# A change to a kernel

A Trainium2 kernel in raw Bass. Each change is traced through the code before it is run; then its result is given, and at the end why.

## The inputs

From the reference program:

~~~python
kernel_name = 'mk_decoder_postln_d1_seqx_r4_c12c78'
~~~

The reference program's inputs, by name, type and shape:

~~~text
x: float32 [16, 112, 256]
ctx_768: float32 [16, 375, 192]
L0_attn_Wq: float32 [256, 256]
L0_attn_Wk: float32 [256, 256]
L0_attn_Wv: float32 [256, 256]
L0_attn_Wfc: float32 [256, 256]
L0_attn_bfc: float32 [256]
L0_attn_gamma: float32 [256]
L0_attn_beta: float32 [256]
L0_xattn_Wq: float32 [256, 256]
L0_xattn_bq: float32 [256]
L0_xattn_Wk: float32 [192, 256]
L0_xattn_bk: float32 [256]
L0_xattn_Wv: float32 [192, 256]
L0_xattn_bv: float32 [256]
L0_xattn_Wo: float32 [256, 256]
L0_xattn_bo: float32 [256]
L0_ffn_w_gate: float32 [704, 256]
L0_ffn_w_up: float32 [704, 256]
L0_ffn_w_down: float32 [256, 704]
~~~

## The kernel

This version passes the check below. Parts that the changes do not touch are left out, as marked.

~~~python
from contextlib import ExitStack
import concourse.bass as bass
from concourse import mybir
F32 = mybir.dt.float32
BF16 = mybir.dt.bfloat16
U32 = mybir.dt.uint32
I32 = mybir.dt.int32
ALU = mybir.AluOpType
ACT = mybir.ActivationFunctionType
X = mybir.AxisListType.X
B, N, D = 16, 112, 256
NK, DC = 375, 192
H, HD = 16, 16
FF, BLK = 704, 16
KC, KP = 3, 125
DK = D // 128
CK = DC // 2
WP, WJ = 88, 8
FT = [(c * 128, min(128, FF - c * 128)) for c in range((FF + 127) // 128)]
TERMS = [(0, 3), (1, 2), (2, 1)]
ROWS = 16 * sum(n for _, n in TERMS)
SHIFT = 3
CLAMP = 10000.0
# ... lines 24 to 35 stand in the diff
    def next(self):
        self.n += 1
        return self.base + self.n
def decoder_layer(nc, x, ctx_in, Wq, Wk, Wv, Wfc, bfc, gamma, beta, xWq, xbq, xWk, xbk, xWv, xbv, xWo, xbo,
                  w_gate, w_up, w_down, out):
    ctx = ExitStack()
    with ctx:
        def sb(name, shape, dt=F32):
            return ctx.enter_context(nc.sbuf_tensor(name, shape, dt))
        credited = []
        def sem(name, credit=0):
            made = ctx.enter_context(nc.semaphore(name))
            if credit:
                credited.append((made, credit))
            return made
        def two(name, credit=0):
            return [sem(f"{name}{p}", credit) for p in range(2)]
        ident = sb("ident", [128, 128])
        identb = sb("identb", [128, 128], BF16)
        x1 = sb("x1", [N, B, D])
        x1T = sb("x1T", [128, DK, B * N])
# ... lines 57 to 59 left out
        wq, wk, wv, wfc = (sb(n, [128, DK, D]) for n in ("wq", "wk", "wv", "wfc"))
        xwq, xwo = (sb(n, [128, DK, D]) for n in ("xwq", "xwo"))
        xwk, xwv = (sb(n, [CK, 2, D]) for n in ("xwk", "xwv"))
        bfc_b, gamma_b, beta_b, bo_b = (sb(n, [N, D]) for n in ("bfc_b", "gamma_b", "beta_b", "bo_b"))
# ... lines 64 to 67 left out
        causal = sb("causal", [N, N])
# ... lines 69 to 71 left out
        place = [0]
        def carve(words):
            place[0] += words
            assert place[0] <= 12288
            return arena[:, place[0] - words:place[0]]
        raw_g = carve(WJ * D).rearrange("p (j k) -> p j k", k=D)
        raw_u = carve(WJ * D).rearrange("p (j k) -> p j k", k=D)
# ... lines 79 to 85 stand in the diff
        hq = [carve(FF) for _ in range(2)]
        fh = [[carve(FF) for _ in range(2)] for _ in range(2)]
        fx = [[carve(D) for _ in range(2)] for _ in range(2)]
        hqT = [carve(len(FT) * N).rearrange("p (c n) -> p c n", n=N) for _ in range(2)]
        att = [carve(D) for _ in range(2)]
        attT = [carve(DK * N).rearrange("p (k n) -> p k n", n=N) for _ in range(2)]
# ... lines 92 to 106 stand in the diff
        mvy, rstdy = ([sb(f"{n}{p}", [N, 2]) for p in range(2)] for n in ("mvy", "rstdy"))
        cx = [sb(f"cx{p}", [KP, KC, DC]) for p in range(2)]
        cxsum = [sb(f"cxsum{p}", [CK, 2]) for p in range(2)]
        cxT = [sb(f"cxT{p}", [CK, 2, NK]) for p in range(2)]
        parts_flat = [sb(f"parts{p}", [128, 3 * DK * (NK + N)], BF16) for p in range(2)]
        parts = [t[:].rearrange("p (t m k) -> p t m k", t=3, m=DK) for t in parts_flat]
        by_head = [t[:, 0:2 * DK * D].bitcast(F32) for t in parts_flat]
        qst = [sb(f"qst{p}", [ROWS + SHIFT, H, N], BF16) for p in range(2)]
        vx = [sb(f"vx{p}", [KP, KC, H, 32]) for p in range(2)]
        nmx = [sb(f"nmx{p}", [N, 3 * H]) for p in range(2)]
        mparts = [sb(f"mparts{p}", [N, 3, H], BF16) for p in range(2)]
        floor = [sb(f"floor{p}", [N, H]) for p in range(2)]
# ... lines 119 to 125 stand in the diff
        vmean = [sb(f"vmean{p}", [128, DK, 1]) for p in range(2)]
        nanmask = sb("nanmask", [128, 1], I32)
        ones = sb("ones", [KP, 128])
        k_dram = nc.dram_tensor("k_parts", [2, 3, 2, HD, H // 2, NK], BF16).ap()
        q_dram = nc.dram_tensor("q_parts", [2, 3, 2, HD, H // 2, N], BF16).ap()
        floor_dram = nc.dram_tensor("floor_rows", [2, H * N], F32).ap()
        ps = ctx.enter_context(nc.psum_tensor("ps", [128, 8 * 512], F32))
        bank = [ps[:, i * 512:(i + 1) * 512] for i in range(8)]
        self_w, cross_w, ffn_w = sem("self_w"), sem("cross_w"), sem("ffn_w")
        consts = sem("consts")
        waits_met = sem("waits_met")
        dve_step = sem("dve_step")
        pool_step = sem("pool_step")
# ... lines 139 to 150 stand in the diff
        vm_ps, vm_ok = sem("vm_ps"), sem("vm_ok")
        split_ok = sem("split_ok")
        to_dram = [two("to_dram_low"), two("to_dram_high")]
        stacked = [two("stacked_low"), two("stacked_high")]
        sx_ps, sx_max = sem("sx_ps"), sem("sx_max", 3)
        neg_ok, mparts_ok, floor_ok = sem("neg_ok"), sem("mparts_ok"), sem("floor_ok")
        mT_ps, mT_ok = sem("mT_ps"), sem("mT_ok")
        mrow_in, floor_out, floor_in = two("mrow_in", 16), two("floor_out", 16), two("floor_in")
        st_ps, exp_ok, clip_ok = sem("st_ps"), sem("exp_ok", 2), sem("clip_ok")
        prob_free = sem("prob_free", 4)
        oT_ok, o_ps, heads_ok = sem("oT_ok", 1), sem("o_ps"), sem("heads_ok")
        nan_cnt, nan_ps, nan_ok = sem("nan_cnt"), sem("nan_ps"), sem("nan_ok")
        bo_ok = sem("bo_ok")
        att_ok, aT_ps, aT_cp, aT_ok = sem("att_ok"), sem("aT_ps"), sem("aT_cp"), sem("aT_ok")
        wo_ps, x2_sum, x2_ok = sem("wo_ps"), sem("x2_sum"), sem("x2_ok")
        xgrid_ok, xq_ok, xqT_ps, xqT_ok = sem("xgrid_ok"), sem("xq_ok"), sem("xqT_ps"), sem("xqT_ok")
        gate_ps, up_ps, silu_ok, hidden_ok = sem("gate_ps"), sem("up_ps"), sem("silu_ok"), sem("hidden_ok")
        hgrid_ok, hq_ok, hqT_ps, hqT_ok = sem("hgrid_ok"), sem("hq_ok"), sem("hqT_ps"), sem("hqT_ok")
        dn_ps, y_sum, y_ok = sem("dn_ps"), sem("y_sum"), sem("y_ok")
        y_out = two("y_out", 16)
        xvar_ok, xroot_ok, yvar_ok, yroot_ok = sem("xvar_ok"), sem("xroot_ok"), sem("yvar_ok"), sem("yroot_ok")
        block = ctx.enter_context(nc.Block())
        @block.sync
        def _(sp):
# ... lines 175 to 178 left out
            sp.dma_start(wv[:], rows_of(Wv)).then_inc(self_w, 16)
            sp.dma_start(wfc[:], rows_of(Wfc)).then_inc(self_w, 16)
            sp.dma_start(bfc_b[:], bfc.partition_broadcast(N)).then_inc(self_w, 16)
            sp.dma_start(gamma_b[:], gamma.partition_broadcast(N)).then_inc(self_w, 16)
            sp.dma_start(beta_b[:], beta.partition_broadcast(N)).then_inc(self_w, 16)
# ... lines 184 to 190 left out
            sp.dma_start(bo_b[:], xbo.partition_broadcast(N)).then_inc(cross_w, 16)
            sp.dma_start(bv_b[:], xbv.partition_broadcast(KP)).then_inc(cross_w, 16)
            for k in range(DK):
                sp.dma_start(bqT[:, k:k + 1], xbq[k * 128:(k + 1) * 128].rearrange("(h d) -> d h", d=HD), allow_slow_non_contiguous=True).then_inc(cross_w, 16)
# ... lines 195 to 205 stand in the diff
                sp.wait_ge(split_ok, 4 * b + 3 + half)
                sp.sem_inc(waits_met, 1)
                if not first:
                    sp.wait_ge(stacked[half][p], 16 * 6 * u)
                    sp.sem_inc(waits_met, 1)
                for to, of in ((k_dram, parts[p][:, :, half, 0:NK]), (q_dram, parts[p][:, :, half, NK:NK + N])):
                    sp.dma_start(to[p, :, half].rearrange("t d h k -> (d h) t k"), of).then_inc(to_dram[half][p], 16)
            def stacks_in(b, u, p, half, first=False):
                sp.wait_ge(to_dram[half][p], 32 * (u + 1))
                sp.sem_inc(waits_met, 1)
                if not first:
                    sp.wait_ge(exp_ok, GROUPS * (b - 2) + GROUPS // 2 * (half + 1) + 2)
                    sp.sem_inc(waits_met, 1)
                lo, hi, row = half * H // 2, (half + 1) * H // 2, 0
                for part, times in TERMS:
                    keys_of = k_dram[p, part, half].rearrange("d h k -> d (h k)").unsqueeze(0).broadcast_to([times, HD, H // 2 * NK])
                    queries_of = q_dram[p, 0:times, half].rearrange("t d h k -> t d (h k)")
                    sp.dma_start(kst[p][row:row + 16 * times, lo:hi, :], keys_of).then_inc(stacked[half][p], 16)
                    sp.dma_start(qst[p][row:row + 16 * times, lo:hi, :], queries_of).then_inc(stacked[half][p], 16)
                    row += 16 * times
            def rows_in(b, u, p):
                sp.wait_ge(mT_ok, b + 1)
                sp.sem_inc(waits_met, 1)
                sp.dma_start(qst[p][ROWS:ROWS + SHIFT], mrow[p][:]).then_inc(mrow_in[p], 16)
            def floor_rows_out(b, u, p):
                sp.dma_start(floor_dram[p].rearrange("(h q) -> h q", h=H), floorT[p][:]).then_inc(floor_out[p], 16)
            def floor_rows(b, u, p, first=False):
                sp.wait_ge(floor_out[p], 16 * (u + 1) + 16)
                sp.sem_inc(waits_met, 1)
                if not first:
                    sp.wait_ge(clip_ok, 4 * b)
                    sp.sem_inc(waits_met, 1)
                sp.dma_start(floor_b[:], floor_dram[p].partition_broadcast(KP)).then_inc(floor_in[p], 16)
            def cross_step(it, s):
# ... lines 240 to 244 left out
                if not static or s + 4 < B:
                    sp.wait_ge(cT_ps, 2 * (it * 2 + s + 3))
                    sp.sem_inc(waits_met, 1)
# ... lines 248 to 252 left out
                if not static or s + 1 < B:
                    rows_in(*seq(it, s + 1))
                    floor_rows_out(*seq(it, s + 1))
            context(*seq(0, 0))
# ... lines 257 to 263 stand in the diff
                for half in range(2):
                    stacks_in(*seq(0, s), half, first=True)
            sp.wait_ge(cT_ps, 4)
            context(*seq(0, 3))
# ... lines 268 to 271 left out
            with sp.Fori(0, LOOPED // 2) as it:
# ... lines 273 to 276 left out
            with sp.Fori(0, B // 2) as it:
                for p in range(2):
                    b = it * 2 + p
                    sp.wait_ge(y_ok, b + 1)
                    sp.sem_inc(waits_met, 1)
# ... lines 282 to 284 left out
            sp.sem_inc(waits_met, 1)
        @block.tensor
        def _(pe):
            def mm(o, l, r, start=True, stop=True):
                return nc.tensor.matmul(o, l, r, start=start, stop=stop)
            def turn(o, i, idt):
                return nc.tensor.transpose(o, i, idt)
            pe.wait_ge(consts, 1)
            n = 0
            for w, raw in enumerate((raw_g, raw_u)):
                pe.wait_ge(w_quant, w + 1)
                for k in range(DK):
                    for jh in range(2):
                        if n >= 8:
                            pe.wait_ge(w_kept, n - 7)
                        for j in range(4):
                            last = turn(bank[n % 8][:, j * WP:(j + 1) * WP], raw[0:WP, jh * 4 + j, k * 128:(k + 1) * 128], ident[0:WP, 0:WP])
# ... lines 302 to 304 left out
            for c, (o, m) in enumerate(FT):
                if n >= 8:
                    pe.wait_ge(w_kept, n - 7)
                for j in range(2):
                    last = turn(bank[n % 8][0:m, j * 128:(j + 1) * 128], raw_d[:, j, o:o + m], ident[:, :])
                last.then_inc(w_turned, 1)
# ... lines 311 to 370 stand in the diff
                if k == 0:
                    pe.wait_ge(c_in[p], 16 * (u + 1))
                for c in range(KC):
                    last = turn(bank[3][0:CK, c * KP:(c + 1) * KP], cx[p][:, c, k * CK:(k + 1) * CK], ident[0:KP, 0:KP])
                last.then_inc(cT_ps, 1)
            def values(b, u, p, chunks):
                for n, c in enumerate(chunks):
                    for k in range(2):
                        last = mm(bank[3][0:KP, n * D:(n + 1) * D], cxT[p][:, k, c * KP:(c + 1) * KP], xwv[:, k, :],
# ... lines 380 to 401 left out
            def scores(b, u, p, h):
                if h % (H // 2) == 0:
                    pe.wait_ge(stacked[h // (H // 2)][p], 16 * 6 * (u + 1))
                if h == 0:
                    pe.wait_ge(sx_max, H * b + 3)
                else:
                    pe.wait_ge(sx_max, H * b + h + 1)
                mm(bank[h % 3][0:N, 0:NK], qst[p][0:ROWS, h, :], kst[p][0:ROWS, h, :]).then_inc(sx_ps, 1)
# ... lines 410 to 418 left out
            def turn_maxima(b, u, p, first=False):
# ... lines 420 to 423 left out
                pe.sem_inc(waits_met, 1)
# ... lines 425 to 621 left out
        def _(act):
            def copy(o, i):
                return nc.scalar.copy(o, i)
            n = 0
            for w, WT in enumerate((wgT, wuT)):
                for k in range(DK):
                    for jh in range(2):
                        act.wait_ge(w_turned, n + 1)
                        copy(WT[:, k, jh * 352:(jh + 1) * 352], bank[n % 8][:, 0:352]).then_inc(w_kept, 1)
                        n += 1
            for c, (o, m) in enumerate(FT):
# ... lines 633 to 663 stand in the diff
                act.wait_ge(cT_ps, 2 * b + k + 1)
                nc.scalar.activation(cxT[p][:, k, :], bank[3][0:CK, 0:NK], ACT.Identity, accum_out=cxsum[p][:, k:k + 1]).then_inc(cT_ok, 1)
            def queries_high(b, u, p, first=False):
                act.wait_ge(q_ps, b + 1)
                act.wait_ge(vx_ok, 1 if first else 2 * b - 1)
                for m in range(DK):
                    nc.scalar.activation(parts[p][:, 0, m, NK:NK + N], bank[3][:, D + m * N:D + (m + 1) * N], ACT.Identity,
                                         bias=bqT[:, m:m + 1]).then_inc(q_hi, 1)
            def keys_high(b, u, p, m, first=False):
# ... lines 673 to 676 left out
                nc.scalar.activation(parts[p][:, 0, m, 0:NK], bank[3][:, 0:NK], ACT.Identity, bias=bkT[:, m:m + 1]).then_inc(k_hi, 1)
# ... lines 678 to 682 left out
            def floor_of(b, u, p):
                act.wait_ge(neg_ok, b + 1)
                nc.scalar.activation(floor[p][:], nmx[p][:, 0:H], ACT.Exp, bias=clampc[:, :]).then_inc(floor_ok, 1)
            def rows_of_maxima(b, u, p):
# ... lines 687 to 690 left out
                copy(floorT[p][:], bank[7][0:H, 256:256 + N]).then_inc(mT_ok, 1)
            def weights(b, u, p, g):
# ... lines 693 to 696 left out
                nc.scalar.activation(prob[i][0:KP, c, :], bank[4 + g % 2][0:KP, 0:4 * N], ACT.Exp,
                                     accum_out=wsum[:, bass.ds(b * GROUPS + g, 1)]).then_inc(exp_ok, 1)
            def heads_sum(b, u, p):
                act.wait_ge(prob_free, 4 * (b + 1) + 4)
                copy(oT[p][:], bank[6][:, 0:4 * N].rearrange("p (i n) -> p i n", n=N)).then_inc(oT_ok, 1)
# ... lines 702 to 753 left out
            def ffn_step(it, s):
# ... lines 755 to 764 left out
                if exists(it, s + 3):
                    b, u, p = seq(it, s + 3)
                    copy(att[p][0:N], heads[:, bass.ds(b, 1), :].rearrange("q b d -> q (b d)")).then_inc(att_ok, 1)
                if exists(it, s + 1):
                    b, u, p = seq(it, s + 1)
                    act.wait_ge(xqT_ps, b + 1)
                    copy(xqT[p], bank[1][:, 0:DK * N].rearrange("p (k n) -> p k n", n=N)).then_inc(xqT_ok, 1)
# ... lines 772 to 783 left out
        def _(dve):
            def grid(steps, P, src, sc_, rs, t0, t1):
# ... lines 786 to 788 left out
                v.tensor_reduce(sc_, blocks(src), X, ALU.max, apply_absolute_value=True).then_inc(dve_step, 1)
                dve.wait_ge(dve_step, steps.next())
                v.tensor_scalar(sc_, sc_, 1.0 / 6.0, 1e-12, ALU.mult, ALU.max).then_inc(dve_step, 1)
                dve.wait_ge(dve_step, steps.next())
                v.reciprocal(rs, sc_).then_inc(dve_step, 1)
                dve.wait_ge(dve_step, steps.next())
                v.tensor_scalar(rs, rs, 1.0 - 2.0 ** -22, None, ALU.mult).then_inc(dve_step, 1)
                dve.wait_ge(dve_step, steps.next())
                v.tensor_tensor(blocks(t0), blocks(src), rs.unsqueeze(2).broadcast_to([P, nb, BLK]), ALU.mult).then_inc(dve_step, 1)
                dve.wait_ge(dve_step, steps.next())
                v.tensor_scalar(t1.bitcast(U32), t0.bitcast(U32), 0x7F800000, None, ALU.bitwise_and).then_inc(dve_step, 1)
                dve.wait_ge(dve_step, steps.next())
                v.tensor_scalar(t1, t1, 1.0, ROUNDER, ALU.max, ALU.mult).then_inc(dve_step, 1)
                dve.wait_ge(dve_step, steps.next())
                v.tensor_tensor(t0, t0, t1, ALU.add).then_inc(dve_step, 1)
                dve.wait_ge(dve_step, steps.next())
# ... lines 805 to 807 left out
            for n, (raw, P, L) in enumerate(((raw_g, WP, WJ * D), (raw_u, WP, WJ * D), (raw_d, 128, 2 * FF))):
# ... lines 809 to 812 left out
                dve.wait_ge(dve_step, steps.next())
                nc.vector.tensor_tensor(flat.rearrange("p (b e) -> p b e", e=BLK), tmp[0][0:P, 0:L].rearrange("p (b e) -> p b e", e=BLK),
                                        s.unsqueeze(2).broadcast_to([P, L // BLK, BLK]), ALU.mult).then_inc(w_quant, 1)
                dve.wait_ge(w_quant, n + 1)
            dve.wait_ge(cross_w, 16 * 11)
            dve.wait_ge(consts, 1)
            for w, P, factor, raw in ((xwq, 128, HD ** -0.5, by_head[0]), (xwk, CK, 1.0, by_head[1])):
                for km in range(2 * DK):
                    columns = slice(km * 128, (km + 1) * 128)
# ... lines 822 to 887 stand in the diff
                else:
                    dve.wait_ge(q_ps, queries_of + 1)
                if not first and chunks[0]:
                    dve.wait_ge(prob_free, 4 * b)
                for n, c in enumerate(chunks):
                    last = nc.vector.tensor_tensor(vx[p][:, c, :, 0:HD], bank[3][0:KP, n * D:(n + 1) * D].rearrange("p (h d) -> p h d", d=HD),
                                                   bv_b[:].rearrange("p (h d) -> p h d", d=HD), ALU.add)
                last.then_inc(vx_ok, 1)
            def queries_rest(b, u, p):
                dve.wait_ge(q_hi, DK * (b + 1))
                for m in range(DK):
                    last = nc.vector.scalar_tensor_tensor(out=rest[p][:, m, NK:NK + N], in0=bank[3][:, D + m * N:D + (m + 1) * N], scalar=bqT[:, m:m + 1],
                                                          in1=parts[p][:, 0, m, NK:NK + N], op0=ALU.add, op1=ALU.subtract)
                last.then_inc(q_rest, 1)
            def keys_rest(b, u, p, m, first=False):
# ... lines 903 to 905 left out
                nc.vector.scalar_tensor_tensor(out=rest[p][:, m, 0:NK], in0=bank[3][:, 0:NK], scalar=bkT[:, m:m + 1],
                                               in1=parts[p][:, 0, m, 0:NK], op0=ALU.add, op1=ALU.subtract).then_inc(k_rest, 1)
            def maxima(b, u, p, *hs):
                for h in hs:
                    dve.wait_ge(sx_ps, H * b + h + 1)
                    nc.vector.tensor_reduce(nmx[p][:, H + h:H + h + 1], bank[h % 3][0:N, 0:NK], X, ALU.max, negate=True).then_inc(sx_max, 1)
            def shifts(b, u, p):
                dve.wait_ge(sx_max, H * (b + 1) + 3)
                nc.vector.tensor_scalar(nmx[p][:, 0:H], nmx[p][:, H:2 * H], CLAMP, -CLAMP, ALU.min, ALU.max).then_inc(neg_ok, 1)
                dve.wait_ge(neg_ok, b + 1)
                nc.vector.tensor_copy(mparts[p][:, 0, :], nmx[p][:, 0:H]).then_inc(dve_step, 1)
                dve.wait_ge(dve_step, steps.next())
                nc.vector.tensor_tensor(nmx[p][:, H:2 * H], nmx[p][:, 0:H], mparts[p][:, 0, :], ALU.subtract).then_inc(dve_step, 1)
                dve.wait_ge(dve_step, steps.next())
                nc.vector.tensor_copy(mparts[p][:, 1, :], nmx[p][:, H:2 * H]).then_inc(dve_step, 1)
                dve.wait_ge(dve_step, steps.next())
                nc.vector.tensor_tensor(mparts[p][:, 2, :], nmx[p][:, H:2 * H], mparts[p][:, 1, :], ALU.subtract).then_inc(mparts_ok, 1)
# ... lines 923 to 928 left out
            def heads_out(b, u, p):
                dve.wait_ge(o_ps, b + 1)
                o4 = bank[7][0:N, :].rearrange("q (h e) -> q h e", e=32)
                nc.vector.reciprocal(rden[p][:], o4[:, :, HD]).then_inc(dve_step, 1)
                dve.wait_ge(dve_step, steps.next())
                nc.vector.tensor_tensor(heads[:, bass.ds(b, 1), :].rearrange("q b (h d) -> q (b h) d", d=HD), o4[:, :, 0:HD],
                                        rden[p][:].unsqueeze(2).broadcast_to([N, H, HD]), ALU.mult).then_inc(heads_ok, 1)
# ... lines 936 to 983 left out
            base = steps.base + steps.n
# ... lines 985 to 995 left out
            base = steps.base + steps.n
# ... lines 997 to 1004 left out
            base = steps.base + steps.n
# ... lines 1006 to 1008 left out
            def ffn_step(it, s):
# ... lines 1010 to 1056 left out
                if exists(it, s - 1):
                    b, u, p = seq(it, s - 1)
                    dve.wait_ge(yroot_ok, b + 1)
                    nc.vector.tensor_scalar(yo[p][0:N], yo[p][0:N], mvy[p][:, 0:1], rstdy[p][:, 1:2], ALU.subtract, ALU.mult).then_inc(y_ok, 1)
                if exists(it, s + 2):
                    dve.wait_ge(x2_ok, it * 2 + s + 3)
                if exists(it, s + 1):
                    dve.wait_ge(hidden_ok, it * 2 + s + 2)
                    dve.sem_inc(waits_met, 1)
            for s in range(-2, 2):
                ffn_step(0, s)
            base = steps.base + steps.n
# ... lines 1069 to 1078 left out
        def _(pool):
            for free, credit in credited:
                pool.sem_inc(free, credit)
            steps = Steps()
            for t in (ident, identb, causal):
                nc.gpsimd.memset(t[:], 0.0).then_inc(pool_step, 1)
                pool.wait_ge(pool_step, steps.next())
            for t in (ident, identb):
                nc.gpsimd.affine_select(out=t[:], in_=t[:], compare_op=ALU.not_equal, fill=1.0, base=0, pattern=[[-1, 128]], channel_multiplier=1).then_inc(pool_step, 1)
                pool.wait_ge(pool_step, steps.next())
            nc.gpsimd.affine_select(out=causal[:], in_=causal[:], compare_op=ALU.is_ge, fill=-3e38, base=0, pattern=[[-1, N]], channel_multiplier=1).then_inc(pool_step, 1)
            pool.wait_ge(pool_step, steps.next())
            nc.gpsimd.memset(mhalf[:], -0.5).then_inc(pool_step, 1)
            pool.wait_ge(pool_step, steps.next())
            nc.gpsimd.memset(clampc[:], -CLAMP).then_inc(pool_step, 1)
            pool.wait_ge(pool_step, steps.next())
            nc.gpsimd.memset(ones[:], 1.0).then_inc(pool_step, 1)
            pool.wait_ge(pool_step, steps.next())
            for p in range(2):
                nc.gpsimd.memset(vx[p][:], 0.0).then_inc(pool_step, 1)
                pool.wait_ge(pool_step, steps.next())
                nc.gpsimd.memset(vx[p][:, :, :, HD:HD + 1], 1.0).then_inc(pool_step, 1)
                pool.wait_ge(pool_step, steps.next())
            nc.gpsimd.memset(flag[:, B * GROUPS:], 0.0).then_inc(consts, 1)
            base = steps.n
            def root(steps, mean_var, to):
                pool.sem_inc(waits_met, 1)
# ... lines 1106 to 1119 stand in the diff
                        pool.wait_ge(to_dram[half][p], 32 * u)
                        pool.sem_inc(waits_met, 1)
                for lo, hi, m in ((0, NK, 0), (NK, NK + N, 0), (NK, NK + N, 1), (0, NK, 1)):
                    if lo:
                        pool.wait_ge(q_rest, b + 1)
                    else:
                        pool.wait_ge(k_rest, DK * b + m + 1)
                    pool.sem_inc(waits_met, 1)
                    nc.gpsimd.tensor_copy(parts[p][:, 1, m, lo:hi], rest[p][:, m, lo:hi]).then_inc(pool_step, 1)
                    pool.wait_ge(pool_step, steps.next())
# ... lines 1130 to 1136 stand in the diff
            with pool.Fori(0, B // 2 - 1) as it:
                steps = Steps(it * 8 + base)
                for s in range(2, 4):
                    split(*seq(it, s))
            assert steps.n == 8
            base += (B // 2 - 1) * 8
            def rescale(grid_ok, b, values, scales, to):
                pool.wait_ge(grid_ok, b + 1)
                pool.sem_inc(waits_met, 1)
# ... lines 1146 to 1148 left out
            def ffn_step(it, s):
# ... lines 1150 to 1156 left out
                if exists(it, s + 2):
                    b, u, p = seq(it, s + 2)
                    pool.wait_ge(xvar_ok, b + 1)
                    root(steps, mv[p], rstd[p]).then_inc(xroot_ok, 1)
                if exists(it, s - 1):
                    b, u, p = seq(it, s - 1)
                    pool.wait_ge(yvar_ok, b + 1)
                    root(steps, mvy[p], rstdy[p]).then_inc(yroot_ok, 1)
# ... lines 1165 to 1167 left out
            base = steps.base + steps.n
# ... lines 1169 to 1198 left out
~~~

## The check

Each version is built for the chip and then run in the instruction-level simulator with its race detector on. The run must end, and the outputs must be finite and agree with the reference within bounds. A version can fail by a data race, a semaphore race, a deadlock, NaN or inf, wrong values, a read of memory that it has not written, or a refusal by the build. The simulator fills memory that was never written with NaN and refuses most reads of bytes that still belong to an earlier tile.

## Change 1, to the kernel above

~~~diff
--- before.py
+++ after.py
@@ -24,12 +24,16 @@
 EPS = 1e-5
 GROUPS = 4 * KC
 ROUNDER = 1.5 * 2.0 ** 22
+TWO_ONES = 1.0 + 0x3F80 * 2.0 ** -23
 LOOPED = B - 6
+SELF_LOOPED = B - 4
 FFN_LOOPED = B - 6
 def exists(it, s):
     return not isinstance(it, int) or 0 <= s < B
 def seq(it, s):
     return it * 2 + s, it + s // 2, s % 2
+def seq4(it, s):
+    return it * 4 + s, it + s // 4, s % 4
 class Steps:
     def __init__(self, base=0):
         self.base, self.n = base, 0
@@ -79,7 +83,8 @@
         raw_d = carve(2 * FF).rearrange("p (j k) -> p j k", k=FF)
         tmp = [carve(WJ * D) for _ in range(3)]
         place[0] = 0
-        kst = [carve(H * NK // 2).bitcast(BF16).rearrange("p (h k) -> p h k", k=NK) for _ in range(2)]
+        kst_words = [carve(H * NK // 2) for _ in range(2)]
+        kst = [w.bitcast(BF16).rearrange("p (h k) -> p h k", k=NK) for w in kst_words]
         prob = [carve(KC * 4 * N).rearrange("p (c n) -> p c n", c=KC) for _ in range(4)]
         place[0] = 0
         hat = [carve(FF) for _ in range(2)]
@@ -92,15 +97,14 @@
         xq = [carve(D) for _ in range(2)]
         xqT = [carve(DK * N).rearrange("p (k n) -> p k n", n=N) for _ in range(2)]
         yo = [carve(D) for _ in range(2)]
-        xs = [sb(f"xs{p}", [N, D]) for p in range(2)]
-        xsT = [sb(f"xsT{p}", [128, DK, N]) for p in range(2)]
-        qkT = [sb(f"qkT{p}", [128, 2 * DK, N]) for p in range(2)]
-        vs = [sb(f"vs{p}", [N, D]) for p in range(2)]
+        place[0] = 0
+        xs, hs, vs, x1s = ([carve(D)[0:N] for _ in range(4)] for _ in range(4))
+        xsT, hT = ([carve(DK * N).rearrange("p (k n) -> p k n", n=N) for _ in range(4)] for _ in range(2))
+        qkT = [carve(2 * DK * N).rearrange("p (k n) -> p k n", n=N) for _ in range(4)]
+        sc, pr, prT = ([carve(N)[0:N] for _ in range(4)] for _ in range(3))
+        row, st_h, st_x = ([carve(6)[0:N] for _ in range(4)] for _ in range(3))
+        mv_h, rstd_h, mv_x, rstd_x = ([carve(2)[0:N] for _ in range(4)] for _ in range(4))
         rest = [sb(f"rest{p}", [128, DK, NK + N]) for p in range(2)]
-        lend = [r[0:N].rearrange("p k n -> p (k n)") for r in rest]
-        sc, pr, prT = ([r[:, i * N:(i + 1) * N] for r in lend] for i in range(3))
-        hs, x1s = ([r[:, 3 * N + i * D:3 * N + (i + 1) * D] for r in lend] for i in range(2))
-        row = [sb(f"row{p}", [N, 4]) for p in range(2)]
         st6 = [sb(f"st6{p}", [N, 6]) for p in range(2)]
         mv = [sb(f"mv{p}", [N, 2]) for p in range(2)]
         rstd = [sb(f"rstd{p}", [N, 2]) for p in range(2)]
@@ -119,7 +123,7 @@
         mrow = [sb(f"mrow{p}", [3 * H, N], BF16) for p in range(2)]
         floorT = [sb(f"floorT{p}", [H, N]) for p in range(2)]
         floor_b = sb("floor_b", [KP, H * N])
-        oT = qkT
+        oT = [sb(f"oT{p}", [128, 4, N]) for p in range(2)]
         rden = [sb(f"rden{p}", [N, H]) for p in range(2)]
         scale = [sb(f"scale{p}", [128, 2 * 128]) for p in range(2)]
         flag = sb("flag", [128, B * GROUPS + 4])
@@ -139,12 +143,13 @@
         w_quant, w_turned, w_kept = sem("w_quant"), sem("w_turned"), sem("w_kept")
         scaled = sem("scaled")
         stacks_one = sem("stacks_one")
-        x_in, xT_ps, xT_ok = two("x_in"), sem("xT_ps"), sem("xT_ok")
-        qk_ps, qk_ok, v_ps, v_ok = sem("qk_ps"), sem("qk_ok"), sem("v_ps"), sem("v_ok")
-        s_ps, s_max, p_ok, pT_ps, pT_ok = sem("s_ps"), sem("s_max"), sem("p_ok"), sem("pT_ps"), sem("pT_ok")
-        pv_ps, var_ok, rstd_ok = sem("pv_ps"), sem("var_ok"), sem("rstd_ok")
+        x_in, xT_ps, xT_ok = [sem(f"x_in{i}") for i in range(4)], sem("xT_ps"), sem("xT_ok")
+        qk_ps, qk_ok, v_ps, v_ok, bfc_ok = sem("qk_ps"), sem("qk_ok"), sem("v_ps"), sem("v_ok"), sem("bfc_ok")
+        s_ps, s_masked, s_max, p_ok, pT_ps, pT_ok = (sem(n) for n in ("s_ps", "s_masked", "s_max", "p_ok", "pT_ps", "pT_ok"))
+        pv_ps, h_sum, hvar_ok, hroot_ok = (sem(n) for n in ("pv_ps", "h_sum", "hvar_ok", "hroot_ok"))
         h_ok, hT_ps, hT_ok, fc_ps = sem("h_ok"), sem("hT_ps"), sem("hT_ok"), sem("fc_ps")
-        x1_ok, x1T_ps, x1T_ok = sem("x1_ok", 1), sem("x1T_ps"), sem("x1T_ok", 1)
+        x1_sum, x1var_ok, x1root_ok = (sem(n) for n in ("x1_sum", "x1var_ok", "x1root_ok"))
+        x1_ok, x1T_ps, x1T_ok = sem("x1_ok"), sem("x1T_ps"), sem("x1T_ok")
         c_in, cT_ps, cT_ok = two("c_in"), sem("cT_ps"), sem("cT_ok")
         k_ps, k_hi, k_rest = sem("k_ps"), sem("k_hi"), sem("k_rest")
         vx_ps, vx_ok, q_ps, q_hi, q_rest = sem("vx_ps"), sem("vx_ok"), sem("q_ps"), sem("q_hi"), sem("q_rest")
@@ -195,11 +200,15 @@
             sp.dma_start(bvT[:], xbv.rearrange("(k p) -> p k", p=128), allow_slow_non_contiguous=True).then_inc(cross_w, 16)
             for k in range(DK):
                 sp.dma_start(bkT[:, k:k + 1], xbk[k * 128:(k + 1) * 128].rearrange("(h d) -> d h", d=HD), allow_slow_non_contiguous=True).then_inc(cross_w, 16)
-            with sp.Fori(0, B // 2) as it:
-                for p in range(2):
-                    sp.wait_ge(x1_ok, 2 * it + 1)
+            sp.wait_ge(w_kept, 14)
+            for b in range(4):
+                sp.dma_start(xs[b], x[b]).then_inc(x_in[b], 16)
+            with sp.Fori(0, B // 4 - 1) as it:
+                for s in range(4, 8):
+                    b, u, q = seq4(it, s)
+                    sp.wait_ge(x1_sum, b - 3)
                     sp.sem_inc(waits_met, 1)
-                    sp.dma_start(xs[p][:], x[it * 2 + p]).then_inc(x_in[p], 16)
+                    sp.dma_start(xs[q], x[b]).then_inc(x_in[q], 16)
             def context(b, u, p):
                 sp.dma_start(cx[p][:], ctx_in[b].rearrange("(p c) d -> p c d", c=KC)).then_inc(c_in[p], 16)
             def parts_out(b, u, p, half, first=False):
@@ -257,7 +266,7 @@
             context(*seq(0, 1))
             sp.wait_ge(cT_ps, 2)
             context(*seq(0, 2))
-            sp.wait_ge(w_kept, 15)
+            sp.wait_ge(stacks_one, 1)
             for s in range(2):
                 for half in range(2):
                     parts_out(*seq(0, s), half, first=True)
@@ -311,60 +320,81 @@
                 n += 1
             pe.wait_ge(w_kept, 14)
             pe.wait_ge(self_w, 16 * 7)
-            with pe.Fori(0, B // 2) as it:
-                for p in range(2):
-                    b = it * 2 + p
-                    pe.wait_ge(x_in[p], 16 * (it + 1))
-                    pe.wait_ge(x1T_ok, 2 * it + 1)
+            def self_step(it, s):
+                a, c, d, e = (seq4(it, s + n) for n in (3, 2, 1, 0))
+                if exists(it, s + 3):
+                    b, u, q = a
+                    pe.wait_ge(x_in[q], 16 * (u + 1))
+                    if not isinstance(it, int) or s > 0:
+                        pe.wait_ge(x1T_ok, b - 3)
                     for k in range(DK):
-                        last = turn(bank[4 * p][:, k * N:(k + 1) * N], xs[p][:, k * 128:(k + 1) * 128], ident[0:N, 0:N])
+                        last = turn(bank[0][:, k * N:(k + 1) * N], xs[q][:, k * 128:(k + 1) * 128], ident[0:N, 0:N])
                     last.then_inc(xT_ps, 1)
-                for p in range(2):
-                    b = it * 2 + p
+                if exists(it, s + 2):
+                    b, u, q = c
+                    pe.wait_ge(qk_ok, b + 1)
+                    if not isinstance(it, int) or b > 0:
+                        pe.wait_ge(s_masked, b)
+                    for k in range(DK):
+                        last = mm(bank[3][0:N, 0:N], qkT[q][:, k, :], qkT[q][:, DK + k, :], start=(k == 0), stop=(k == DK - 1))
+                    last.then_inc(s_ps, 1)
+                if exists(it, s + 1):
+                    b, u, q = d
+                    pe.wait_ge(pT_ok, b + 1)
+                    pe.wait_ge(v_ok, b + 1)
+                    if not isinstance(it, int) or b > 0:
+                        pe.wait_ge(h_sum, b)
+                    mm(bank[5][0:N, 0:D], prT[q], vs[q]).then_inc(pv_ps, 1)
+                if exists(it, s):
+                    b, u, q = e
+                    pe.wait_ge(hT_ok, b + 1)
+                    if not isinstance(it, int) or b > 0:
+                        pe.wait_ge(x1_sum, b)
+                    for k in range(DK):
+                        last = mm(bank[7][0:N, 0:D], hT[q][:, k, :], wfc[:, k, :], start=(k == 0), stop=(k == DK - 1))
+                    last.then_inc(fc_ps, 1)
+                if exists(it, s + 3):
+                    b, u, q = a
                     pe.wait_ge(xT_ok, b + 1)
+                    if not isinstance(it, int) or b > 0:
+                        pe.wait_ge(qk_ok, b)
                     for w, W in enumerate((wq, wk)):
                         for m in range(DK):
                             for k in range(DK):
-                                last = mm(bank[4 * p + 1][:, (w * DK + m) * N:(w * DK + m + 1) * N], W[:, k, m * 128:(m + 1) * 128],
-                                          xsT[p][:, k, :], start=(k == 0), stop=(k == DK - 1))
+                                last = mm(bank[1][:, (w * DK + m) * N:(w * DK + m + 1) * N], W[:, k, m * 128:(m + 1) * 128],
+                                          xsT[q][:, k, :], start=(k == 0), stop=(k == DK - 1))
                     last.then_inc(qk_ps, 1)
+                if exists(it, s + 2):
+                    b, u, q = c
+                    pe.wait_ge(p_ok, b + 1)
+                    turn(bank[4][0:N, 0:N], pr[q], ident[0:N, 0:N]).then_inc(pT_ps, 1)
+                if exists(it, s + 3):
+                    b, u, q = a
+                    if not isinstance(it, int) or b > 0:
+                        pe.wait_ge(v_ok, b)
                     for k in range(DK):
-                        last = mm(bank[4 * p + 2][0:N, 0:D], xsT[p][:, k, :], wv[:, k, :], start=(k == 0), stop=(k == DK - 1))
+                        last = mm(bank[2][0:N, 0:D], xsT[q][:, k, :], wv[:, k, :], start=(k == 0), stop=(k == DK - 1))
                     last.then_inc(v_ps, 1)
-                for p in range(2):
-                    b = it * 2 + p
-                    pe.wait_ge(qk_ok, b + 1)
-                    for k in range(DK):
-                        last = mm(bank[4 * p + 3][0:N, 0:N], qkT[p][:, k, :], qkT[p][:, DK + k, :], start=(k == 0), stop=(k == DK - 1))
-                    last.then_inc(s_ps, 1)
-                for p in range(2):
-                    b = it * 2 + p
-                    pe.wait_ge(p_ok, b + 1)
-                    turn(bank[4 * p][0:N, 0:N], pr[p], ident[0:N, 0:N]).then_inc(pT_ps, 1)
-                for p in range(2):
-                    b = it * 2 + p
-                    pe.wait_ge(pT_ok, b + 1)
-                    pe.wait_ge(v_ok, b + 1)
-                    mm(bank[4 * p + 1][0:N, 0:D], prT[p], vs[p][:]).then_inc(pv_ps, 1)
-                for p in range(2):
-                    b = it * 2 + p
+                if exists(it, s + 1):
+                    b, u, q = d
                     pe.wait_ge(h_ok, b + 1)
                     for k in range(DK):
-                        last = turn(bank[4 * p][:, k * N:(k + 1) * N], hs[p][:, k * 128:(k + 1) * 128], ident[0:N, 0:N])
+                        last = turn(bank[6][:, k * N:(k + 1) * N], hs[q][:, k * 128:(k + 1) * 128], ident[0:N, 0:N])
                     last.then_inc(hT_ps, 1)
-                for p in range(2):
-                    b = it * 2 + p
-                    pe.wait_ge(hT_ok, b + 1)
+                if exists(it, s):
+                    b, u, q = e
+                    pe.wait_ge(x1_ok, b + 1)
                     for k in range(DK):
-                        last = mm(bank[4 * p + 1][0:N, 0:D], xsT[p][:, k, :], wfc[:, k, :], start=(k == 0), stop=(k == DK - 1))
-                    last.then_inc(fc_ps, 1)
-                for p in range(2):
-                    b = it * 2 + p
-                    pe.wait_ge(x1_ok, b + 2)
-                    for k in range(DK):
-                        last = turn(bank[4 * p][:, k * N:(k + 1) * N], x1s[p][:, k * 128:(k + 1) * 128], ident[0:N, 0:N])
+                        last = turn(bank[0][:, (DK + k) * N:(DK + k + 1) * N], x1s[q][:, k * 128:(k + 1) * 128], ident[0:N, 0:N])
                     last.then_inc(x1T_ps, 1)
-            pe.wait_ge(x1T_ok, B + 1)
+            for s in range(-3, 1):
+                self_step(0, s)
+            with pe.Fori(0, SELF_LOOPED // 4) as it:
+                for s in range(1, 5):
+                    self_step(it, s)
+            for s in range(SELF_LOOPED + 1, B):
+                self_step(0, s)
+            pe.wait_ge(x1T_ok, B)
             pe.wait_ge(cross_w, 16 * 11)
             pe.wait_ge(scaled, 9)
             def turn_context(b, u, p, k):
@@ -633,31 +663,36 @@
                 act.wait_ge(w_turned, n + 1)
                 copy(wdT[0:m, c, :], bank[n % 8][0:m, 0:D]).then_inc(w_kept, 1)
                 n += 1
-            with act.Fori(0, B // 2) as it:
-                for p in range(2):
-                    b = it * 2 + p
+            def self_step(it, s):
+                if exists(it, s + 3):
+                    b, u, q = seq4(it, s + 3)
                     act.wait_ge(xT_ps, b + 1)
-                    copy(xsT[p][:], bank[4 * p][:, 0:DK * N].rearrange("p (k n) -> p k n", n=N)).then_inc(xT_ok, 1)
-                for p in range(2):
-                    b = it * 2 + p
+                    copy(xsT[q], bank[0][:, 0:DK * N].rearrange("p (k n) -> p k n", n=N)).then_inc(xT_ok, 1)
+                if exists(it, s + 2):
+                    b, u, q = seq4(it, s + 2)
+                    act.wait_ge(s_max, b + 1)
+                    nc.scalar.activation(pr[q], sc[q], ACT.Exp, bias=row[q][:, 0:1], accum_out=row[q][:, 1:2]).then_inc(p_ok, 1)
+                    act.wait_ge(pT_ps, b + 1)
+                    copy(prT[q], bank[4][0:N, 0:N]).then_inc(pT_ok, 1)
+                if exists(it, s + 3):
+                    b, u, q = seq4(it, s + 3)
                     act.wait_ge(v_ps, b + 1)
-                    copy(vs[p][:], bank[4 * p + 2][0:N, 0:D]).then_inc(v_ok, 1)
-                for p in range(2):
-                    b = it * 2 + p
-                    act.wait_ge(s_max, b + 1)
-                    nc.scalar.activation(pr[p], sc[p], ACT.Exp, bias=row[p][:, 0:1], accum_out=row[p][:, 1:2]).then_inc(p_ok, 1)
-                for p in range(2):
-                    b = it * 2 + p
-                    act.wait_ge(pT_ps, b + 1)
-                    copy(prT[p], bank[4 * p][0:N, 0:N]).then_inc(pT_ok, 1)
-                for p in range(2):
-                    b = it * 2 + p
+                    copy(vs[q], bank[2][0:N, 0:D]).then_inc(v_ok, 1)
+                if exists(it, s + 1):
+                    b, u, q = seq4(it, s + 1)
                     act.wait_ge(hT_ps, b + 1)
-                    copy(xsT[p][:], bank[4 * p][:, 0:DK * N].rearrange("p (k n) -> p k n", n=N)).then_inc(hT_ok, 1)
-                for p in range(2):
-                    b = it * 2 + p
+                    copy(hT[q], bank[6][:, 0:DK * N].rearrange("p (k n) -> p k n", n=N)).then_inc(hT_ok, 1)
+                if exists(it, s):
+                    b, u, q = seq4(it, s)
                     act.wait_ge(x1T_ps, b + 1)
-                    copy(x1T[:, :, bass.ds(b * N, N)], bank[4 * p][:, 0:DK * N].rearrange("p (k n) -> p k n", n=N)).then_inc(x1T_ok, 1)
+                    copy(x1T[:, :, bass.ds(b * N, N)], bank[0][:, DK * N:2 * DK * N].rearrange("p (k n) -> p k n", n=N)).then_inc(x1T_ok, 1)
+            for s in range(-3, 1):
+                self_step(0, s)
+            with act.Fori(0, SELF_LOOPED // 4) as it:
+                for s in range(1, 5):
+                    self_step(it, s)
+            for s in range(SELF_LOOPED + 1, B):
+                self_step(0, s)
             act.wait_ge(cross_w, 16 * 11)
             act.wait_ge(scaled, 9)
             def context_turned(b, u, p, k):
@@ -822,66 +857,73 @@
                     nc.vector.tensor_scalar(w[:].rearrange("p k n -> p (k n)")[:, columns].rearrange("p (d h) -> p h d", d=HD),
                                             raw[0:P, columns].rearrange("p (h d) -> p h d", d=HD), factor, None, ALU.mult).then_inc(scaled, 1)
             nc.vector.tensor_scalar(bqT[:], bqT[:], HD ** -0.5, None, ALU.mult).then_inc(scaled, 1)
-            dve.wait_ge(w_kept, 14)
-            for p in range(2):
-                last = nc.vector.memset(kst[p][ROWS:ROWS + SHIFT], 1.0)
-            last.then_inc(w_kept, 1)
             def centre(steps, stats, mean_var, y):
                 nc.vector.bn_stats(stats[:], y).then_inc(dve_step, 1)
                 dve.wait_ge(dve_step, steps.next())
                 dve.sem_inc(waits_met, 1)
                 return nc.vector.bn_aggr(mean_var[:], stats[:])
             dve.wait_ge(self_w, 16 * 7)
-            base = steps.n
-            STEPS = 18
-            with dve.Fori(0, B // 2) as it:
-                steps = Steps(it * STEPS + base)
-                for p in range(2):
-                    b = it * 2 + p
-                    dve.wait_ge(qk_ps, b + 1)
-                    nc.vector.tensor_copy(qkT[p][:], bank[4 * p + 1][:, 0:4 * N].rearrange("p (k n) -> p k n", n=N)).then_inc(qk_ok, 1)
-                for p in range(2):
-                    b = it * 2 + p
+            def self_step(it, s):
+                if exists(it, s + 2):
+                    b, u, q = seq4(it, s + 2)
                     dve.wait_ge(s_ps, b + 1)
-                    nc.vector.scalar_tensor_tensor(out=sc[p], in0=bank[4 * p + 3][0:N, 0:N], scalar=D ** -0.5, in1=causal[:],
-                                                           op0=ALU.mult, op1=ALU.add).then_inc(dve_step, 1)
-                    dve.wait_ge(dve_step, steps.next())
-                    nc.vector.tensor_reduce(row[p][:, 0:1], sc[p], X, ALU.max, negate=True).then_inc(s_max, 1)
-                for p in range(2):
-                    b = it * 2 + p
+                    nc.vector.scalar_tensor_tensor(out=sc[q], in0=bank[3][0:N, 0:N], scalar=D ** -0.5, in1=causal[:],
+                                                   op0=ALU.mult, op1=ALU.add).then_inc(s_masked, 1)
+                    dve.wait_ge(s_masked, b + 1)
+                    nc.vector.tensor_reduce(row[q][:, 0:1], sc[q], X, ALU.max, negate=True).then_inc(s_max, 1)
+                if exists(it, s + 1):
+                    b, u, q = seq4(it, s + 1)
                     dve.wait_ge(p_ok, b + 1)
-                    nc.vector.reciprocal(row[p][:, 2:3], row[p][:, 1:2]).then_inc(dve_step, 1)
+                    nc.vector.reciprocal(row[q][:, 2:3], row[q][:, 1:2]).then_inc(dve_step, 1)
                     dve.wait_ge(dve_step, steps.next())
                     dve.wait_ge(pv_ps, b + 1)
                     dve.wait_ge(v_ok, b + 1)
-                    nc.vector.scalar_tensor_tensor(out=hs[p], in0=bank[4 * p + 1][0:N, 0:D], scalar=row[p][:, 2:3], in1=vs[p][:],
-                                                           op0=ALU.mult, op1=ALU.add).then_inc(dve_step, 1)
+                    nc.vector.scalar_tensor_tensor(out=hs[q], in0=bank[5][0:N, 0:D], scalar=row[q][:, 2:3], in1=vs[q],
+                                                   op0=ALU.mult, op1=ALU.add).then_inc(h_sum, 1)
+                    dve.wait_ge(h_sum, b + 1)
+                    centre(steps, st_h[q], mv_h[q], hs[q]).then_inc(hvar_ok, 1)
+                if exists(it, s):
+                    b, u, q = seq4(it, s)
+                    dve.wait_ge(fc_ps, b + 1)
+                    dve.wait_ge(bfc_ok, b + 1)
+                    nc.vector.tensor_tensor(x1s[q], bank[7][0:N, 0:D], xs[q], ALU.add).then_inc(x1_sum, 1)
+                    dve.wait_ge(x1_sum, b + 1)
+                    centre(steps, st_x[q], mv_x[q], x1s[q]).then_inc(x1var_ok, 1)
+                if exists(it, s + 1):
+                    b, u, q = seq4(it, s + 1)
+                    dve.wait_ge(hroot_ok, b + 1)
+                    nc.vector.tensor_scalar(hs[q], hs[q], mv_h[q][:, 0:1], rstd_h[q][:, 1:2], ALU.subtract, ALU.mult).then_inc(dve_step, 1)
                     dve.wait_ge(dve_step, steps.next())
-                    centre(steps, st6[p], mv[p], hs[p]).then_inc(var_ok, 1)
-                for p in range(2):
-                    b = it * 2 + p
-                    dve.wait_ge(rstd_ok, 4 * it + p + 1)
-                    nc.vector.tensor_scalar(hs[p], hs[p], mv[p][:, 0:1], rstd[p][:, 1:2], ALU.subtract, ALU.mult).then_inc(dve_step, 1)
+                    nc.vector.tensor_tensor(hs[q], hs[q], gamma_b[:], ALU.mult).then_inc(dve_step, 1)
                     dve.wait_ge(dve_step, steps.next())
-                    nc.vector.tensor_tensor(hs[p], hs[p], gamma_b[:], ALU.mult).then_inc(dve_step, 1)
+                    nc.vector.tensor_tensor(hs[q], hs[q], beta_b[:], ALU.add).then_inc(h_ok, 1)
+                if exists(it, s + 3):
+                    b, u, q = seq4(it, s + 3)
+                    dve.wait_ge(qk_ps, b + 1)
+                    nc.vector.tensor_copy(qkT[q], bank[1][:, 0:4 * N].rearrange("p (k n) -> p k n", n=N)).then_inc(qk_ok, 1)
+                if exists(it, s):
+                    b, u, q = seq4(it, s)
+                    dve.wait_ge(x1root_ok, b + 1)
+                    nc.vector.tensor_scalar(x1[:, b, :], x1s[q], mv_x[q][:, 0:1], rstd_x[q][:, 1:2], ALU.subtract, ALU.mult).then_inc(dve_step, 1)
                     dve.wait_ge(dve_step, steps.next())
-                    nc.vector.tensor_tensor(hs[p], hs[p], beta_b[:], ALU.add).then_inc(h_ok, 1)
-                for p in range(2):
-                    b = it * 2 + p
-                    dve.wait_ge(fc_ps, b + 1)
-                    nc.vector.tensor_tensor(x1s[p], bank[4 * p + 1][0:N, 0:D], xs[p][:], ALU.add).then_inc(dve_step, 1)
-                    dve.wait_ge(dve_step, steps.next())
-                    nc.vector.tensor_tensor(x1s[p], x1s[p], bfc_b[:], ALU.add).then_inc(dve_step, 1)
-                    dve.wait_ge(dve_step, steps.next())
-                    centre(steps, st6[p], mv[p], x1s[p]).then_inc(var_ok, 1)
-                for p in range(2):
-                    b = it * 2 + p
-                    dve.wait_ge(rstd_ok, 4 * it + 2 + p + 1)
-                    nc.vector.tensor_scalar(x1[:, b, :], x1s[p], mv[p][:, 0:1], rstd[p][:, 1:2], ALU.subtract, ALU.mult)
-                    nc.vector.tensor_scalar(x1s[p], x1s[p], mv[p][:, 0:1], rstd[p][:, 1:2], ALU.subtract, ALU.mult).then_inc(x1_ok, 1)
-            assert steps.n == STEPS
-            base += B // 2 * STEPS
-            steps = Steps(base)
+                    nc.vector.tensor_scalar(x1s[q], x1s[q], mv_x[q][:, 0:1], rstd_x[q][:, 1:2], ALU.subtract, ALU.mult).then_inc(x1_ok, 1)
+            for s in range(-3, 1):
+                self_step(0, s)
+            base = steps.base + steps.n
+            SS = 24
+            with dve.Fori(0, SELF_LOOPED // 4) as it:
+                steps = Steps(it * SS + base)
+                for s in range(1, 5):
+                    self_step(it, s)
+            assert steps.n == SS, steps.n
+            steps = Steps(base + SELF_LOOPED // 4 * SS)
+            for s in range(SELF_LOOPED + 1, B):
+                self_step(0, s)
+            dve.wait_ge(x1T_ok, B)
+            dve.wait_ge(x1_ok, B)
+            for p in range(2):
+                last = nc.vector.memset(kst_words[p][ROWS:ROWS + SHIFT], TWO_ONES)
+            last.then_inc(stacks_one, 1)
             def values(b, u, p, chunks, first=False, queries_of=None):
                 if queries_of is None:
                     dve.wait_ge(vx_ps, 2 * b + (1 if chunks[0] else 2))
@@ -1106,14 +1148,33 @@
                 nc.gpsimd.tensor_scalar(to[:, 0:1], mean_var[:, 1:2], EPS, None, ALU.add).then_inc(pool_step, 1)
                 pool.wait_ge(pool_step, steps.next())
                 return nc.gpsimd.tensor_tensor(to[:, 1:2], to[:, 0:1], mhalf[0:N, :], ALU.pow)
-            with pool.Fori(0, B // 2) as it:
-                steps = Steps(it * 4 + base)
-                for r in range(2):
-                    for p in range(2):
-                        pool.wait_ge(var_ok, 4 * it + 2 * r + p + 1)
-                        root(steps, mv[p], rstd[p]).then_inc(rstd_ok, 1)
-            base += B // 2 * 4
+            pool.wait_ge(self_w, 16 * 7)
+            def self_step(it, s):
+                if exists(it, s + 1):
+                    b, u, q = seq4(it, s + 1)
+                    pool.wait_ge(hvar_ok, b + 1)
+                    root(steps, mv_h[q], rstd_h[q]).then_inc(hroot_ok, 1)
+                if exists(it, s):
+                    b, u, q = seq4(it, s)
+                    pool.wait_ge(x1var_ok, b + 1)
+                    root(steps, mv_x[q], rstd_x[q]).then_inc(x1root_ok, 1)
+                if exists(it, s + 3):
+                    b, u, q = seq4(it, s + 3)
+                    pool.wait_ge(xT_ps, b + 1)
+                    pool.sem_inc(waits_met, 1)
+                    nc.gpsimd.tensor_tensor(xs[q], xs[q], bfc_b[:], ALU.add).then_inc(bfc_ok, 1)
             steps = Steps(base)
+            for s in range(-3, 1):
+                self_step(0, s)
+            base = steps.base + steps.n
+            with pool.Fori(0, SELF_LOOPED // 4) as it:
+                steps = Steps(it * 8 + base)
+                for s in range(1, 5):
+                    self_step(it, s)
+            assert steps.n == 8
+            steps = Steps(base + SELF_LOOPED // 4 * 8)
+            for s in range(SELF_LOOPED + 1, B):
+                self_step(0, s)
             def split(b, u, p, first=False):
                 if not first:
                     for half in range(2):
@@ -1130,7 +1191,7 @@
                     nc.gpsimd.tensor_tensor(parts[p][:, 2, m, lo:hi], rest[p][:, m, lo:hi], parts[p][:, 1, m, lo:hi], ALU.subtract).then_inc(split_ok, 1)
             split(*seq(0, 0), first=True)
             split(*seq(0, 1), first=True)
-            pool.wait_ge(x1_ok, B + 1)
+            pool.wait_ge(x1_ok, B)
             pool.wait_ge(cross_w, 16 * 11)
             nc.gpsimd.tensor_tensor(x1[:], x1[:], bo_b[:].unsqueeze(1).broadcast_to([N, B, D]), ALU.add).then_inc(bo_ok, 1)
             base = steps.base + steps.n
~~~

### Trace

1. Hunks in order.
- Constants: TWO_ONES, SELF_LOOPED = 12, seq4 (item, use count, slot mod 4).
- kst_words: an fp32 view of kst.
- Self-attention buffers move into the arena, four slots each; xs, xsT, qkT, vs and the lend views go.
- oT gets its own tensors.
- Semaphores: four x_in, new bfc_ok, s_masked, h_sum, hvar/hroot, x1_sum, x1var/x1root; credits leave x1_ok and x1T_ok.
- SP: xs preload of four, then a loop gated by x1_sum; the w_kept 15 wait becomes stacks_one 1.
- PE, ACT, DVE, Pool: a skewed self_step over items a=s+3, c=s+2, d=s+1, e=s, with banks 0 to 7 by stage.
- DVE: the kst ones memset moves after self-attention. Pool: bfc is added into xs; x1_ok wait is B.

2. Space. 16·256 = 4096, then 8·224 gives 5888, 4·448 gives 7680, 12·112 gives 9024, 12·6 gives 9096, and 16·2 gives 9128 words, below the assert's 12288. Outside the arena, the removed xs, xsT, vs and row exceed nothing gained: oT replaces qkT at the same size. The allocation shrinks.

3. Trips. s=-3..0 is the prologue; the loop runs 12//4 = 3 trips of s=1..4, steps 1 to 12; the tail is 13, 14, 15. Item a is 4..15 in the loop. SP loads 0..3, then three trips of 4..7, items 4..15. For b=4, u=1, q=0 and PE waits x_in[0] at 32, the second load. Step counts: DVE takes reciprocal 1, two centres 2, h normalise 2, x1 normalise 1, so 6 a step and 24 a trip, equal to SS. Pool takes two roots, 8 a trip. Both asserts hold.

4. Does the skew deadlock? At step s PE needs qk_ok for c, pT_ok and v_ok for d, and hT_ok for e, all produced in step s-1. Then qk of a needs xT_ok of a, ACT's first act of the step. pT of c needs p_ok, from DVE's mask (its first act) and ACT's exp. hT of d needs h_ok, after DVE's pv and fc work, both of which PE issued earlier in the step. DVE takes fc of e before normalising d; PE's fc precedes both. Pool's hroot, x1root order matches DVE's hvar, x1var order. Pool's bfc for item e was added three steps earlier. No cycle appears.

5. Arena lifetimes. SP loads xs after `sp.wait_ge(w_kept, 14)`, when all weight transposes have been copied, so raw data is dead and tmp was consumed before w_quant. Reloading xs[q] for b waits `x1_sum, b - 3`, the DVE read of item b-4, itself after Pool's bfc_ok and PE's xT_ps. At the end DVE waits x1T_ok 16 and x1_ok 16 before the kst memset, and SP waits stacks_one. TWO_ONES is 0x3F803F80, two bf16 ones; the memset starts at partition 96. These hold.

6. PSUM reuse, banks 1 to 7. Bank 1 waits qk_ok b; bank 2 v_ok b; bank 3 s_masked b; bank 5 h_sum b; bank 7 x1_sum b. Bank 4 for c is preceded by `pe.wait_ge(pT_ok, b + 1)` for d=c-1. Bank 6 for d is preceded by hT_ok for e=d-1. In the tail these d and e blocks still exist when the next write does: step 14's hT 15 follows hT_ok 15. Each is closed by its own previous reader.

7. Bank 0 has two users: xT in columns 0:224 and x1T in 224:448. Which wait keeps x1T of e from overwriting x1T of e-1 before ACT has read it? The e block waits only `pe.wait_ge(x1_ok, b + 1)`, a DVE event. The reader is ACT's `copy(x1T[...], bank[0][:, DK * N:2 * DK * N]...)`, reported by x1T_ok. The only x1T_ok wait inside self_step is in the a block: `pe.wait_ge(x1T_ok, b - 3)`. At step 1, a=4, x1T_ok 1: item 0 copied before item 1 is written. At step 12, a=15, x1T_ok 12: items 0..11 copied before item 12. Within the loop this also protects xT against the x1T reader, and xT_ok protects the converse.

8. Tail step 13: a=16, so `exists` is false and the x1T_ok wait is absent. PE writes x1T 13 with ACT's read of x1T 12 to be ordered. PE waits p_ok 16 in this step, signalled by ACT's exp of item 15, which ACT issues after copying x1T 12. ScalarE is a strict FIFO by the Trainium skill's PSUM page, though that alone is thin as a completion claim. This place is at best indirectly ordered.

9. Tail step 14: d=15, e=14. ACT's step 13 order is exp 15, prT 15, hT 14, x1T 13; its step 14 is hT 15, x1T 14. PE's waits in step 14 before the x1T 14 write are:
- pT_ok 16 and v_ok 16: ACT acts before x1T 13.
- h_sum 15: DVE.
- hT_ok 15: ACT's hT 14, also before x1T 13.
- x1_sum 14, h_ok 16, x1_ok 15: DVE.

Could DVE carry the order? For d=15 it waits p_ok 16, pv_ps, v_ok and hroot_ok; for e=14 it waits fc_ps 15, bfc_ok 15 and x1root_ok 15. Pool waits hvar, x1var and earlier xT_ps. None needs x1T_ok 14 or an ACT instruction after the x1T 13 copy. hT_ok 16, which would come after it, is waited on only in step 15.

10. So PE's transpose of x1s for item 14 writes bank 0 columns 224:448, partitions 0 to 127, while ACT's copy of item 13 from those bytes has no edge to it. Step 15 repeats this: hT_ok 16 precedes ACT's x1T 14 copy, and PE writes x1T 15 with nothing naming x1T_ok 15. The final `pe.wait_ge(x1T_ok, B)` comes after both writes. The PSUM page says a TensorE write and a ScalarE read in one bank and quadrant must be guarded by semaphore; here the bytes coincide too.

11. Remaining places. DVE waits qk_ps before overwriting a qkT slot four items old, and PE's earlier score matmul precedes that matmul in program order. vs, prT, hT and x1s slots are reused after the same four-step distance, with a PE or DVE wait between. Pool's GpSimd operands (xs, bfc_b, mv, rstd) are SBUF. Pool waits self_w before reading bfc_b.

12. Weighing. In practice ACT's copy is likely to finish during the long fc, normalise and root chain, so values would probably be right and no hang is seen. A detector judging order by semaphores should flag bank 0 in tail steps 14 and 15; one that looks only at overlap in time might not. No other fault is met earlier. The forecast is a data race on bank 0 between the x1T transpose and ACT's previous x1T copy.

Verdict before the run: it fails with a data race (chance of passing: 21 in 100).

### Result

The version failed with a data race.

~~~text
PsumBankConflict: PSUM bank conflict (core 0): PE WRITE(ps) and the earlier Activation READ(ps) both use PSUM bank 0, partitions 0-31, and nothing orders them: the earlier instruction is Activation instruction #107 and engine PE is only synchronized with Activation instructions through #106.
Prior Instruction I-3212 : ACT TensorCopy wait:S[x1T_ps]>=14 out=[dt.float32@x1T_set+1456:[[3584, 128], [1792, 2], [1, 112]]] in=[dt.float32@ps_set+224:[[4096, 128], [1, 224]]]  update:S[x1T_ok]++1
Current Instruction I-938 :  PE Matmult wait:S[x1_ok]>=15 out=[dt.float32@ps_set+224:[[4096, 128], [1, 112]]] in=[dt.float32@ident_set:[[128, 112], [1, 112]], dt.float32@arena_set+3584:[[12288, 112], [1, 128]]] start_tensor_calc=True stop_tensor_calc=True is_transpose=True tile_size=(128, 128) tile_position=(0, 0) 
~~~

## Trying a fix

Steps 9 and 10 of the trace found it. The prior instruction's `x1T_ps` 14 is ACT's copy of item 13; PE's `x1_ok` 15 is the transpose of item 14. Every e block needs `x1T_ok` b before that transpose, including tail steps 13 and 15.

~~~diff
--- before.py
+++ after.py
@@ -384,4 +384,6 @@
                 if exists(it, s):
                     b, u, q = e
+                    if not isinstance(it, int) or b > 0:
+                        pe.wait_ge(x1T_ok, b)
                     pe.wait_ge(x1_ok, b + 1)
                     for k in range(DK):
~~~

The wait for `x1T_ok` b covers ACT's copy of item b-1, which ACT issues in the previous step, so no cycle arises. In the loop it repeats the count of the a block; in tail steps 13 to 15 it supplies the missing edge. No count or space changes. The remaining risk is a fault after self-attention, around the reused arena or the left-out lines, that this stop hid. Chance of passing: 85 in 100.

The patched version passed the check.

The run confirms that this wait closes the reported race; the patched version was not run on a chip. The patch cures the fault. "Every e block needs" it is too wide, and so is naming tail step 13 beside 14 and 15, both there and in the forecast: `p_ok` 16 already ordered step 13, and the a block's wait ordered the loop. In those steps the wait repeats existing order, so no overlap is given up; steps 14 and 15 do need it.

## Why change 1 failed

The Trainium skill's PSUM page asks for a semaphore guard by bank × quadrant. Before the change, `x1T_ok` at `2 * it + 1` (one credited) held each trip's first writes until the previous trip's x1T copies were done.

On a chip the page predicts a collision, with mostly wrong data in ACT's read, if the two overlap; the long chain before I-938 makes overlap unlikely (not run), but no instruction excludes it.

The trace in hindsight. Steps 7, 9 and 10 decided it. Step 4 is false in "all produced in step s-1": `v_ok` for item d = s+1 comes from the block for item s+3 at step s-2; the absence of a cycle is unaffected. Step 8's doubt about step 13 is settled: the first report is at item 14, since `p_ok` 16 follows ACT's item 12 copy. Step 12's doubt whether the checker would flag it is settled too: it objects to missing order. Step 10's repeat at step 15 was not reached in the failing run, but its count holds, and the patched version closes it. Step 5's account of the raw and tmp data rests in part on left-out lines; the steps that decided the verdict do not.

To carry over. When a software-pipelined loop guards one stage's PSUM bank with a wait placed in another stage's block, rerun the tail steps where that block no longer exists and list which of the reader's instructions the writer still knows.
